# A change to a kernel

A Trainium2 kernel in raw Bass. Each change is traced through the code before it is run; then its result is given, and at the end why.

## The inputs

From the reference program:

~~~python
kernel_name = 'mk_adj_resnorm_d4_adj_r2_55eff1'
~~~

The reference program's inputs, by name, type and shape:

~~~text
x: float32 [128, 128, 256]
adj: float32 [128, 128, 128]
L0_gnn_W1: float32 [512, 256]
L0_gnn_b1: float32 [512]
L0_gnn_gamma: float32 [512]
L0_gnn_beta: float32 [512]
L0_gnn_W2: float32 [256, 512]
L0_gnn_b2: float32 [256]
L1_gnn_W: float32 [256, 512]
L2_gnn_W1: float32 [256, 256]
L2_gnn_b1: float32 [256]
L2_gnn_W2: float32 [256, 256]
L2_gnn_b2: float32 [256]
L2_gnn_W3: float32 [256, 256]
L2_gnn_b3: float32 [256]
L3_gnn_kernel: float32 [256, 256]
~~~

## The kernel

This version passes the check below. Parts that the changes do not touch are left out, as marked.

~~~python
from contextlib import ExitStack
import concourse.bass as bass
from concourse import mybir
F32 = mybir.dt.float32
F32R = mybir.dt.float32r
ALU = mybir.AluOpType
ACT = mybir.ActivationFunctionType
AX_X = mybir.AxisListType.X
LN_EPS = 1e-5
DEG_EPS = 1e-6
TINY = 1.1754944e-38
BANK = dict(R0=1, R1=0, Ax2=0, Tr=0, GP=4, H1=1, Gx=1, XAB=2, AXB=2, TK=2, H2=0, xT=4, P=4,
            H2W=6, H1W=6, G=(5, 7), AP3=7, Ax3=7, W2=2, BW=3)
BANKS = 8
BANK_OF = {
    ('G', 0): (2, 3), ('W2', 0): 0, ('Tr', 0): 1, ('G', 1): (4, 5), ('Gx', 0): 6, ('BW', 0): 7, ('R0', 0): 2,
    ('G', 2): (0, 1), ('Tr', 1): 3, ('R1', 0): 6, ('Gx', 1): 4, ('P', 0): 5, ('R0', 1): 2, ('Tr', 2): 4,
    ('R1', 1): 7, ('Gx', 2): 0, ('G', 3): (1, 2), ('P', 1): 5, ('GP', 0): 7, ('Tr', 3): 2, ('R1', 2): 3,
    ('xT', 0): 0, ('G', 4): (4, 5), ('XAB', 0): 6, ('GP', 1): 0, ('R0', 3): 3, ('AXB', 0): 4, ('P', 2): 6,
    ('Tr', 4): 1, ('xT', 1): 2, ('R1', 3): 3, ('XAB', 1): 4, ('P', 3): 2, ('H1', 0): 6, ('AXB', 1): 4,
    ('Gx', 4): 7, ('H1W', 0): 0, ('GP', 2): 6, ('H2', 0): 4, ('R0', 4): 5, ('R1', 4): 7, ('xT', 2): 1,
    ('G', 5): (2, 3), ('H2W', 0): 4, ('GP', 3): 6, ('H1', 1): 5, ('XAB', 2): 0, ('H1W', 1): 4, ('Tr', 5): 5,
    ('H2', 1): 7, ('P', 4): 0, ('H2W', 1): 4, ('Gx', 5): 2, ('Ax2', 2): 3, ('xT', 3): 5, ('TK', 0): 6,
    ('H1', 2): 2, ('XAB', 3): 3, ('GP', 4): 6, ('H1W', 2): 5, ('AXB', 3): 0, ('H2', 2): 2, ('TK', 1): 3,
    ('R0', 61): 5, ('G', 62): (6, 7), ('H2W', 58): 3, ('AP3', 58): 1, ('Tr', 62): 2, ('Ax2', 59): 5,
    ('xT', 60): 6, ('Gx', 62): 7, ('H1', 59): 3, ('XAB', 60): 4, ('R0', 62): 0, ('R1', 62): 1,
    ('G', 63): (6, 7), ('P', 61): 2, ('AXB', 60): 4, ('Gx', 63): 7, ('H2', 59): 1, ('P', 62): 2,
    ('GP', 61): 6, ('H2W', 59): 4, ('R0', 63): 5, ('Ax3', 58): 1, ('xT', 61): 7, ('R1', 63): 6,
    ('AP3', 59): 4, ('GP', 62): 5, ('H1', 60): 7, ('AXB', 61): 0, ('TK', 58): 6, ('P', 63): 2,
    ('H1W', 60): 4, ('H2', 60): 7, ('Ax2', 61): 6, ('Ax3', 59): 0, ('xT', 62): 1, ('H2W', 60): 4,
    ('H1', 61): 5, ('XAB', 62): 6, ('GP', 63): 2, ('AP3', 60): 3, ('TK', 59): 1, ('H1W', 61): 5,
# ... lines 32 to 36 left out
FIRST, LAST = 7, 62
MASKED = 60
def build(nc, x, adjT, w1T, w2T, wab, v1, v2, v3, wk, columns, rows, eye, out):
    NP, C, GP_, D = x.shape
# ... lines 41 to 43 left out
    with ExitStack() as ctx:
        def sb(name, shape, dt=F32):
            return ctx.enter_context(nc.sbuf_tensor(name, [C, *shape], dt))
        def hi_lo(name, shape):
            return [sb(f"{name}_hi", shape, F32R), sb(f"{name}_lo", shape, F32R)]
        def sem(name):
            return ctx.enter_context(nc.semaphore(name))
        psum = ctx.enter_context(nc.psum_tensor("psum", [C, BANKS, 512], F32))
        w2g = sb("w2g", [KH, D])
        w1T_s, w2c_s = hi_lo("w1T", [KD, DH]), hi_lo("w2c", [KH, D + 2])
        wab_s, wk_s = hi_lo("wab", [KD, 2 * D]), hi_lo("wk", [KD, D])
        v_s = [hi_lo(f"v{j}", [KD, D]) for j in range(3)]
        columns_s, rows_b = sb("columns", [3 * KH + 2 * KD]), sb("rows", [2, D])
        gamma_c, beta_c, b1_c = (columns_s[:, j * KH:(j + 1) * KH] for j in range(3))
        c1_c, c2_c = (columns_s[:, 3 * KH + j * KD:3 * KH + (j + 1) * KD] for j in range(2))
        b2half, c3_b = sb("b2half", [D]), rows_b[:, 1]
        beta_b, w2mean, betaW = sb("beta_b", [KH, C]), sb("w2mean", [D]), sb("betaW", [D])
        ones, ident = sb("ones", [C]), sb("ident", [C])
        eps_c = sb("eps_c", [1])
        RING = 4
        x_in = sb("x_in", [RING, 2, D])
        at_in = sb("at_in", [RING, 2, C])
        HT = sb("HT", [2, C], F32R)
        ht_count, be = sb("ht_count", [2]), sb("be", [2])
        be_inv, be_r, be_rest = sb("be_inv", [2]), sb("be_r", [2], F32R), sb("be_rest", [2])
        BH = sb("BH", [2, 2 * C + 2], F32R)
        dn_max, dn_inv, dinv = sb("dn_max", [2]), sb("dn_inv", [2]), sb("dinv", [2])
        Gl, Gd = sb("Gl", [2, C]), sb("Gd", [2, C])
        GT = [sb(f"GT{b}", [2, C]) for b in range(2)]
        GT_s = [hi_lo(f"GT{b}", [2, C]) for b in range(2)]
# ... lines 74 to 82 stand in the diff
        A = [hi_lo(f"A{b}", [2, C]) for b in range(RING)]
        A_f = [sb(f"A{b}_f", [2, C]) for b in range(RING)]
        degm, rdeg = sb("degm", [2]), sb("rdeg", [2])
        x1 = [sb(f"x1{b}", [2, D]) for b in range(2)]
        x1T = hi_lo("x1T", [KD, 2, C])
        xa, xbw = sb("xa", [2, D]), hi_lo("xbw", [2, D + 2])
        x2, x2c = sb("x2", [2, D]), [sb(f"x2c{b}", [2, D]) for b in range(2)]
        ax2 = hi_lo("ax2", [KD, 2, C])
        h1_f, h1_s, h1w = sb("h1_f", [KD, 2, C]), hi_lo("h1", [KD, 2, C]), sb("h1w", [2, D])
        h2_f, h2_s, h2w = sb("h2_f", [KD, 2, C]), hi_lo("h2", [KD, 2, C]), hi_lo("h2w", [2, D])
        x3 = sb("x3", [2, D])
        nz, nz_count, mask = sb("nz", [2, D]), sb("nz_count", [2]), sb("mask", [2])
        ax3 = hi_lo("ax3", [KD, 2, C])
        tk = sb("tk", [2, D])
        x4 = [sb(f"x4{b}", [2, D]) for b in range(2)]
        w1T_f = r_f[:].rearrange("p (k a) g c -> p k (a g c)", k=KD)
        wab_f = [h1_f[:].rearrange("p m g c -> p (m g c)"), h2_f[:].rearrange("p m g c -> p (m g c)")]
        v_f, wk_f = [x3[:], x4[0][:], x4[1][:]], tk[:]
        class Norm:
            def __init__(self, name, sums=True, lag=0, moments=None):
                if sums:
                    self.s = sb(f"{name}_s", [2, D])
                self.st, self.pad, self.lag = sb(f"{name}_st", [2, 6]), sb(f"{name}_pad", [1]), lag
                self.moments = sb(f"{name}_mv", [2, 2])
                if moments is not None:
                    self.in_psum = psum[:, moments, 0:4].rearrange("p (g t) -> p g t", g=2)
                self.std, self.rstd = sb(f"{name}_std", [2]), sb(f"{name}_rstd", [2])
                self.shift, self.shifted = sb(f"{name}_shift", [2]), sem(f"{name}_shifted")
                self.summed, self.stats = sem(f"{name}_summed"), sem(f"{name}_stats")
                self.varied, self.rooted = sem(f"{name}_varied"), sem(f"{name}_rooted")
                self.inverted, self.done = sem(f"{name}_inverted"), sem(f"{name}_done")
            def mv(self, p):
                return self.in_psum if self.lag and FIRST <= p + self.lag < LAST else self.moments
        n1, n2 = Norm("n1", sums=False), Norm("n2", lag=2, moments=BANK["H1W"])
        n3, n4 = Norm("n3", lag=4, moments=BANK["AP3"]), Norm("n4", lag=5, moments=BANK["H1"])
        w2T_f = [n3.s[:], n4.s[:]]
        eye_loaded, columns_loaded, rows_loaded, w2_loaded = (
            sem(s) for s in ("eye_loaded", "columns_loaded", "rows_loaded", "w2_loaded"))
        wab_loaded = [sem(f"wab_loaded{j}") for j in range(2)]
        v_loaded = [sem(f"v_loaded{j}") for j in range(4)]
        w1_loaded = [sem(f"w1_loaded{j}") for j in range(2)]
        table_loaded = sem("table_loaded")
        consts_step, beta_made, w1_hi, w1_lo, w2_scaled, w2_step = (
            sem(s) for s in ("consts_step", "beta_made", "w1_hi", "w1_lo", "w2_scaled", "w2_step"))
        betaW_made, wab_hi, wab_lo, v_hi, v_lo, b2_made = (
            sem(s) for s in ("betaW_made", "wab_hi", "wab_lo", "v_hi", "v_lo", "b2_made"))
        x_loaded, at_loaded = ([sem(f"{name}_loaded{j}") for j in range(RING)] for name in ("x", "at"))
        stored = [sem(f"stored{j}") for j in range(2)]
        pe_did = {s: sem(f"pe_{s}") for s in BANK}
        ht_made, ht_counted, be_max, be_made, be_hi, be_lo, bh_high, bh_made = (
            sem(s) for s in ("ht_made", "ht_counted", "be_max", "be_made", "be_hi", "be_lo", "bh_high", "bh_made"))
        dn_step, dinv_made, gl_made, gd_made = (sem(s) for s in ("dn_step", "dinv_made", "gl_made", "gd_made"))
        w_hi, w_lo, gt_made, gx_hi, gx_lo = (sem(s) for s in ("w_hi", "w_lo", "gt_made", "gx_hi", "gx_lo"))
# ... lines 136 to 143 stand in the diff
        gt_hi, gt_lo = sem("gt_hi"), sem("gt_lo")
        a_hi, a_lo, a_copied = sem("a_hi"), sem("a_lo"), sem("a_copied")
        x1T_hi, x1T_lo = sem("x1T_hi"), sem("x1T_lo")
        xa_out, xbw_hi, xbw_lo = sem("xa_out"), sem("xbw_hi"), sem("xbw_lo")
        agg_made = sem("agg_made")
        x2c_made = sem("x2c_made")
        ax2_hi, ax2_lo = sem("ax2_hi"), sem("ax2_lo")
        h1_relu, h1_hi, h1_lo, h1w_out = (sem(s) for s in ("h1_relu", "h1_hi", "h1_lo", "h1w_out"))
        h2_relu, h2_hi, h2_lo, h2w_hi, h2w_lo = (sem(s) for s in ("h2_relu", "h2_hi", "h2_lo", "h2w_hi", "h2w_lo"))
        x3_nz, mask_made = sem("x3_nz"), sem("mask_made")
        tk_masked = sem("tk_masked")
        ax3_hi, ax3_lo, tk_relu = sem("ax3_hi"), sem("ax3_lo"), sem("tk_relu")
        def begun(pair):
            return pair >= 0
        def upto(pair):
# ... lines 159 to 168 stand in the diff
            return ap.bitcast(F32)
        def bc(ap, shape, axis):
            return ap.unsqueeze(axis).to_broadcast(shape)
        def low(e, dst, src, signal):
            return e.tensor_tensor(dst[1][:], src, f(dst[0][:]), ALU.subtract).then_inc(signal, 1)
        def low_r(e, p, h):
            e.wait_ge(r_hi[h], upto(p))
            if begun(p - 1):
                e.wait_ge(pe_did["P"], upto(p - 1))
            half = slice(2 * h, 2 * h + 2)
            e.tensor_tensor(r_s[1][:, half], r_f[:, half], f(r_s[0][:, half]), ALU.subtract).then_inc(r_lo[h], 1)
        def add_squares(e, p):
            e.wait_ge(sq_made, upto(p))
            if begun(p - 1):
                e.wait_ge(sq_sum, upto(p - 1))
            e.tensor_tensor(sq2[:], sq[:, 0:2], sq[:, 2:4], ALU.add).then_inc(sq_half, 1)
        def sum_squares(e, p):
# ... lines 186 to 193 stand in the diff
            if begun(p - 1):
                e.wait_ge(pe_did["GP"], upto(p - 1))
            low(e, p_s, p_f[:], p_lo)
        def make_xb(e, p):
            e.wait_ge(b2_made, 1)
            e.wait_ge(x_loaded[p % RING], inputs(p))
            if begun(p - 1):
                e.wait_ge(n1.summed, upto(p - 1))
            e.tensor_tensor(xb[:], x_in[:, p % RING], bc(b2half[:], [C, 2, D], 1), ALU.add).then_inc(xb_made, 1)
        def low_A(e, p):
            e.wait_ge(a_hi, upto(p))
            if begun(p - 1):
                e.wait_ge(a_lo, upto(p - 1))
            low(e, A[p % RING], at_in[:, p % RING], a_lo)
        def low_h1(e, p):
            e.wait_ge(h1_hi, upto(p))
            low(e, h1_s, h1_f[:], h1_lo)
        def low_h2(e, p):
            e.wait_ge(h2_hi, upto(p))
            low(e, h2_s, h2_f[:], h2_lo)
        def sum_n4(e, p):
            if p >= MASKED:
                e.wait_ge(tk_relu, upto(p))
                e.wait_ge(n4.done, upto(p - 1))
                e.tensor_tensor(n4.s[:], tk[:], x3[:], ALU.add).then_inc(n4.summed, 1)
            else:
                e.wait_ge(tk_masked, upto(p))
                e.tensor_tensor(n4.s[:], n4.s[:], x3[:], ALU.add).then_inc(n4.summed, 1)
# ... lines 222 to 235 left out
            if begun(j - 1):
                e.wait_ge(v_lo, j)
            dst, src = ((v_s + [wk_s])[j], (v_f + [wk_f])[j])
            low(e, dst, src, v_lo)
        block = ctx.enter_context(nc.Block())
        @block.sync
        def _(sp):
            def load_at(p):
                sp.dma_start(at_in[:, p % RING], adjT[p]).then_inc(at_loaded[p % RING], 16)
            def load_x(p):
                sp.dma_start(x_in[:, p % RING], x[p]).then_inc(x_loaded[p % RING], 16)
            def input_free(p):
                sp.wait_ge(pe_did["Gx"], upto(p))
                sp.wait_ge(xb_made, upto(p))
                sp.wait_ge(pe_did["G"], upto(p))
                sp.wait_ge(w_lo, upto(p))
                sp.wait_ge(a_copied, upto(p))
                sp.wait_ge(a_lo, upto(p))
            def reload(p):
                input_free(p - RING)
                load_at(p)
                load_x(p)
# ... lines 258 to 274 stand in the diff
                half = slice(h * 2 * C, (h + 1) * 2 * C)
                sp.dma_start(w1T_f[:, :, half], w1T[:, :, half]).then_inc(w1_loaded[h], 16)
            def load_wab(kk):
                sp.dma_start(wab_f[kk], wab[:, kk]).then_inc(wab_loaded[kk], 16)
            def load_v(j):
                dst, src = ((v_f + [wk_f])[j], (v1, v2, v3, wk)[j])
                sp.dma_start(dst, src).then_inc(v_loaded[j], 16)
            def fill():
                load_at(0)
                sp.dma_start(columns_s[:], columns).then_inc(columns_loaded, 16)
                load_w2(1)
                load_at(1)
                load_w2(0)
                sp.dma_start(ident[:], eye).then_inc(eye_loaded, 16)
                load_w1(0)
                load_at(2)
                load_v(1)
                load_x(0)
                load_wab(0)
                load_at(3)
                load_w1(1)
                load_v(2)
                load_wab(1)
                load_v(0)
                load_x(3)
                load_x(2)
                sp.dma_start(rows_b[:], rows.partition_broadcast(C)).then_inc(rows_loaded, 16)
                load_x(1)
                load_v(3)
                reload(4)
                reload(5)
                reload(6)
                reload(7)
                store(0)
                reload(8)
                store(1)
# ... lines 311 to 318 stand in the diff
                body(n)
            for j in range(2):
                sp.wait_ge(stored[j], 16 * NP // 2)
        @block.tensor
        def _(pe):
            ALL = slice(None)
            def mm(o, a, b, start, stop):
                return pe.matmul(o, a, b, start=start, stop=stop)
            def early(o, terms, state, start=True):
                for t, ab in enumerate(terms):
                    a, b = ab
                    mm(o, a[0], b[0], start and t == 0, False)
                    mm(o, a[1 - state], b[state], False, False)
            def late(o, terms, state, stop=True):
                for t, ab in enumerate(terms):
                    a, b = ab
                    last = mm(o, a[state], b[1 - state], False, stop and t == len(terms) - 1)
                return last
            def part(s, *idx):
                return [s[0][idx], s[1][idx]]
            def cols(m):
                return slice(m * C, (m + 1) * C)
# ... lines 341 to 355 left out
            def Tr(p):
                if p == 0:
                    pe.wait_ge(eye_loaded, 16)
                pe.wait_ge(gd_made, upto(p))
                for g in range(2):
                    last = pe.transpose(psum[:, bank("Tr", p), cols(g)], Gd[:, g, :], ident[:])
# ... lines 362 to 365 left out
                propagate_T("Gx", p, x_in[:, p % RING], GT[p % 2])
            def R(p, h):
                if p == 0:
                    pe.wait_ge(w1_lo, h + 1)
                outs = [(psum[:, bank(f"R{h}", p), (m % 2) * 2 * C:(m % 2 + 1) * 2 * C],
                         [(part(w1T_s, ALL, kk, cols(m)), part(gx, ALL, kk)) for kk in range(KD)])
                        for m in (2 * h, 2 * h + 1)]
                pe.wait_ge(gx_hi, upto(p))
                for j, (o, terms) in enumerate(outs):
                    early(o, terms, 0)
                    if j == 0:
                        pe.wait_ge(gx_lo, upto(p))
                    last = late(o, terms, 0)
                last.then_inc(pe_did[f"R{h}"], 1)
            def P(p, h):
                if p == 0 and h == 0:
                    pe.wait_ge(w2_step, 4)
                outs = [(psum[:, bank("P", p) + g, 0:D + 2],
                         [(part(r_s, ALL, m, g), part(w2c_s, ALL, m)) for m in (2 * h, 2 * h + 1)]) for g in range(2)]
                pe.wait_ge(r_hi[h], upto(p))
                for o, terms in outs:
# ... lines 387 to 397 stand in the diff
            def GP(p):
                outs = [(psum[:, bank("GP", p), g * D:(g + 1) * D],
                         [(part(GT_s[p % 2], ALL, g), part(p_s, ALL, g))]) for g in range(2)]
                pe.wait_ge(p_hi, upto(p))
                pe.wait_ge(gt_lo, upto(p))
                for j, (o, terms) in enumerate(outs):
                    early(o, terms, 0)
                    if j == 0:
                        pe.wait_ge(p_lo, upto(p))
                    last = late(o, terms, 0)
                last.then_inc(pe_did["GP"], 1)
            def xT(p):
                pe.wait_ge(n1.done, upto(p))
                for m in range(KD):
                    for g in range(2):
                        last = pe.transpose(psum[:, bank("xT", p), (2 * m + g) * C:(2 * m + g + 1) * C],
                                            x1[p % 2][:, g, cols(m)], ident[:])
                last.then_inc(pe_did["xT"], 1)
            def XAB(p):
                if p == 0:
                    pe.wait_ge(wab_lo, 2)
# ... lines 419 to 421 left out
                for o, terms in outs:
                    early(o, terms, 1)
                pe.wait_ge(x1T_lo, upto(p))
                for o, terms in outs:
                    last = late(o, terms, 1)
                last.then_inc(pe_did["XAB"], 1)
            def AXB(p):
# ... lines 429 to 435 left out
                for o, terms in outs:
                    early(o, terms, 0)
                pe.wait_ge(xbw_lo, upto(p))
                for o, terms in outs:
                    last = late(o, terms, 0)
# ... lines 441 to 445 left out
            def H1(p):
# ... lines 447 to 452 left out
                for j, (o, terms) in enumerate(outs):
                    early(o, terms, 0)
                    if j == 0:
                        pe.wait_ge(ax2_lo, upto(p))
                    last = late(o, terms, 0)
                last.then_inc(pe_did["H1"], 1)
            def H1W(p):
# ... lines 460 to 463 left out
                for j, (o, terms) in enumerate(outs):
                    early(o, terms, 1)
                    if j == 0:
                        pe.wait_ge(h1_lo, upto(p))
                    last = late(o, terms, 1)
# ... lines 469 to 472 left out
            def H2W(p):
# ... lines 474 to 477 left out
                for j, (o, terms) in enumerate(outs):
                    early(o, terms, 1)
                    if j == 0:
                        pe.wait_ge(h2_lo, upto(p))
                    last = late(o, terms, 1)
                last.then_inc(pe_did["H2W"], 1)
            def AP3(p):
# ... lines 485 to 487 left out
                for j, (o, terms) in enumerate(outs):
                    early(o, terms, 0)
                    if j == 0:
                        pe.wait_ge(h2w_lo, upto(p))
                    last = late(o, terms, 0)
# ... lines 493 to 496 left out
            def TK(p):
# ... lines 498 to 501 left out
                for j, (o, terms) in enumerate(outs):
                    early(o, terms, 1)
                    if j == 0:
                        pe.wait_ge(ax3_lo, upto(p))
                    last = late(o, terms, 1)
# ... lines 507 to 521 left out
            def fill():
# ... lines 523 to 541 left out
                P(0, 0)
                pe.wait_ge(r_relu[0], 1)
                R(1, 0)
                P(0, 1)
                squares(0)
# ... lines 547 to 554 left out
                pe.wait_ge(p_made, 1)
                P(1, 0)
                pe.wait_ge(r_relu[1], 2)
                GP(0)
                pe.wait_ge(gd_made, 4)
                R(2, 0)
                P(1, 1)
                Tr(3)
                squares(1)
# ... lines 564 to 570 left out
                pe.wait_ge(p_made, 2)
# ... lines 572 to 575 left out
                GP(1)
# ... lines 577 to 581 left out
                P(2, 0)
                P(2, 1)
                pe.wait_ge(gx_lo, 4)
                Tr(4)
                squares(2)
# ... lines 587 to 596 left out
                P(3, 0)
                pe.wait_ge(p_made, 3)
# ... lines 599 to 601 left out
                P(3, 1)
# ... lines 603 to 605 left out
                GP(2)
                squares(3)
# ... lines 608 to 616 left out
                pe.wait_ge(p_made, 4)
# ... lines 618 to 621 left out
                GP(3)
# ... lines 623 to 638 left out
                P(4, 0)
                P(4, 1)
# ... lines 641 to 646 left out
                squares(4)
# ... lines 648 to 660 left out
                GP(4)
                pe.wait_ge(x1T_lo, 4)
                H1W(2)
                pe.wait_ge(p_made, 5)
# ... lines 665 to 690 left out
                P(5, 0)
                P(5, 1)
                squares(5)
# ... lines 694 to 704 left out
                pe.wait_ge(p_made, 6)
                GP(5)
                pe.wait_ge(n2.summed, 5)
                TK(2)
            def body(n):
                pe.wait_ge(gx_lo, n)
                R(n - 1, 0)
                pe.wait_ge(h2_relu, n - 3)
                R(n - 1, 1)
                pe.wait_ge(p_made, n - 1)
                pe.wait_ge(ax3_lo, n - 4)
                G(n)
                xT(n - 2)
                pe.wait_ge(h1w_out, n - 3)
                pe.wait_ge(n2.shifted, n - 2)
                H2W(n - 4)
                pe.wait_ge(r_relu[1], n)
                Ax2(n - 3)
                pe.wait_ge(tk_relu, n - 4)
                XAB(n - 2)
                pe.wait_ge(r_relu[0], n)
                H1(n - 3)
                pe.wait_ge(gd_made, n + 1)
                AP3(n - 4)
                pe.wait_ge(x1T_lo, n - 1)
# ... lines 730 to 735 stand in the diff
                pe.wait_ge(h2w_lo, n - 3)
                H1W(n - 3)
                Ax3(n - 4)
                pe.wait_ge(h1_relu, n - 2)
                pe.wait_ge(n4.shifted, n - 4)
# ... lines 741 to 750 stand in the diff
                pe.wait_ge(ax3_lo, 58)
                pe.wait_ge(h1w_out, 59)
                pe.wait_ge(n2.shifted, 60)
                G(62)
                pe.wait_ge(n2.summed, 60)
                H2W(58)
                pe.wait_ge(h2_relu, 59)
                R(61, 1)
                pe.wait_ge(gx_lo, 62)
                AP3(58)
                pe.wait_ge(tk_relu, 58)
                Tr(62)
                pe.wait_ge(r_relu[0], 62)
                Ax2(59)
                pe.wait_ge(gd_made, 63)
                xT(60)
                Gx(62)
                pe.wait_ge(h2w_lo, 59)
                H1(59)
                pe.wait_ge(ax2_lo, 60)
                pe.wait_ge(n1.done, 61)
                XAB(60)
# ... lines 773 to 781 left out
                P(61, 0)
                P(61, 1)
                squares(61)
# ... lines 785 to 792 left out
                pe.wait_ge(p_made, 62)
                P(62, 0)
                pe.wait_ge(h1w_out, 60)
                GP(61)
                P(62, 1)
# ... lines 798 to 800 left out
                squares(62)
# ... lines 802 to 811 left out
                pe.wait_ge(p_made, 63)
                XAB(61)
                pe.wait_ge(r_relu[0], 64)
                GP(62)
# ... lines 816 to 823 left out
                P(63, 0)
                pe.wait_ge(n3.summed, 60)
                H1W(60)
                P(63, 1)
# ... lines 828 to 834 left out
                squares(63)
# ... lines 836 to 842 left out
                pe.wait_ge(p_made, 64)
                GP(63)
# ... lines 845 to 904 left out
            for n in range(FIRST, LAST):
# ... lines 906 to 908 left out
        def _(act):
# ... lines 910 to 946 left out
            def round_r(p, h):
                act.wait_ge(r_relu[h], upto(p))
                if begun(p - 1):
                    act.wait_ge(pe_did["P"], upto(p - 1))
# ... lines 951 to 970 left out
            def round_GT(p):
                if begun(p - 2):
                    act.wait_ge(pe_did["GP"], upto(p - 2))
# ... lines 974 to 985 left out
            def round_p(p):
                act.wait_ge(p_made, upto(p))
                if begun(p - 1):
                    act.wait_ge(pe_did["GP"], upto(p - 1))
                copy(p_s[0][:], p_f[:]).then_inc(p_hi, 1)
            def square_mean(p):
                b = bank("P", p)
                act.wait_ge(pe_did["P"], upto(p))
                act.activation(h_mean2[:], psum[:, b:b + 2, D], ACT.Square, scale=1.0 / DH).then_inc(hm2, 1)
            def root_h(p):
                act.wait_ge(hve, upto(p))
                act.activation(h_std[:], h_veps[:], ACT.Sqrt).then_inc(hstd, 1)
# ... lines 998 to 1087 left out
            def fill():
# ... lines 1089 to 1120 left out
                root_h(0)
                relu_r(1, 1)
                round_p(0)
# ... lines 1124 to 1136 left out
                root_h(1)
                copy_GT(3)
                high_x1T(0)
                round_p(1)
# ... lines 1141 to 1161 left out
                root_h(2)
# ... lines 1163 to 1166 left out
                round_p(2)
# ... lines 1168 to 1178 left out
                root_h(3)
                round_h2(0)
                root(n1, 2)
                round_p(3)
# ... lines 1183 to 1214 left out
                root_h(4)
                relu_h1(2)
                round_p(4)
# ... lines 1218 to 1251 left out
                root_h(5)
                round_GT(6)
                make_x3(2)
                round_p(5)
# ... lines 1256 to 1263 left out
                relu_tk(2)
            def body(n):
                make_x2(n - 3)
                relu_r(n - 1, 0)
                relu_r(n - 1, 1)
                high_x1T(n - 2)
                round_r(n - 1, 0)
                high_h2w(n - 4)
                round_r(n - 1, 1)
                high_ax2(n - 3)
                square_r(n - 1)
                copy_A(n - 1)
                high_xbw(n - 2)
                copy_xa(n - 2)
                if n + 1 < NP:
                    round_weights(n + 1)
                relu_h1(n - 3)
                round_h1(n - 3)
                if n + 1 < NP:
                    round_inverse(n + 1)
                root(n3, n - 4)
# ... lines 1285 to 1296 stand in the diff
                root(n2, n - 2)
                make_x4(n - 5)
                root(n1, n - 1)
                relu_tk(n - 4)
            def drain():
                relu_r(61, 0)
                round_r(61, 0)
                high_h2w(58)
                make_x2(59)
                copy_GT(62)
                high_ax2(59)
                high_x1T(60)
                relu_r(61, 1)
                round_weights(63)
                round_r(61, 1)
                round_inverse(63)
                high_gx(62)
                relu_h1(59)
                square_r(61)
                relu_r(62, 0)
                round_GT(62)
                root(n3, 58)
# ... lines 1319 to 1323 left out
                root_h(61)
# ... lines 1325 to 1327 left out
                round_p(61)
# ... lines 1329 to 1341 left out
                root_h(62)
                relu_r(63, 0)
                high_x1T(61)
                round_p(62)
# ... lines 1346 to 1372 left out
                root_h(63)
                copy_A(63)
                high_h2w(60)
                round_p(63)
# ... lines 1377 to 1435 left out
            for n in range(FIRST, LAST):
# ... lines 1437 to 1439 left out
        def _(dve):
            def flat(b):
                return psum[:, b, 0:2 * D]
            def sum_in_psum(p, g):
                return psum[:, bank("GP", p), g * D:(g + 1) * D]
# ... lines 1445 to 1503 left out
            def count_nonzero(p):
# ... lines 1505 to 1507 left out
                for g in range(2):
                    last = dve.tensor_scalar(nz[:, g, :], x3[:, g, :], 0.0, 0.0, ALU.not_equal, ALU.add,
# ... lines 1510 to 1513 left out
            def scale_G(p):
# ... lines 1515 to 1518 left out
                dve.tensor_reduce(dn, psum[:, both, 2 * C:2 * C + 2], AX_X, ALU.add).then_inc(dn_step, 1)
# ... lines 1520 to 1526 left out
                dve.wait_ge(dinv_made, upto(p))
                if begun(p - 1):
                    dve.wait_ge(pe_did["Tr"], upto(p - 1))
                dve.tensor_tensor(Gl[:], psum[:, both, C:2 * C], bc(dinv[:], [C, 2, C], 2),
                                  ALU.mult).then_inc(gl_made, 1)
                dve.wait_ge(gl_made, upto(p))
                for g in range(2):
                    last = dve.scalar_tensor_tensor(out=Gd[:, g, :], in0=psum[:, b[g], 0:C],
                                                    scalar=dinv[:, g:g + 1], in1=Gl[:, g, :],
                                                    op0=ALU.mult, op1=ALU.add)
                last.then_inc(gd_made, 1)
            def count_edges(p):
                dve.wait_ge(at_loaded[p % RING], inputs(p))
                if begun(p - 1):
                    dve.wait_ge(pe_did["G"], upto(p - 1))
                dve.tensor_scalar(HT[:], at_in[:, p % RING], 0.0, None, ALU.not_equal).then_inc(ht_made, 1)
                dve.wait_ge(ht_made, upto(p))
                dve.tensor_reduce(ht_count[:], f(HT[:]), AX_X, ALU.add).then_inc(ht_counted, 1)
            def invert_edges(p):
                dve.wait_ge(ht_counted, upto(p))
                dve.tensor_scalar(be[:], ht_count[:], 1.0, None, ALU.max).then_inc(be_max, 1)
                dve.wait_ge(be_max, upto(p))
# ... lines 1549 to 1576 stand in the diff
                dve.scalar_tensor_tensor(out=h_veps[:], in0=h_var, scalar=LN_EPS,
                                         in1=eps_c[:].to_broadcast([C, 2]),
                                         op0=ALU.add, op1=ALU.max).then_inc(hve, 1)
            def make_p(p):
                b = bank("P", p)
                dve.wait_ge(hstd, upto(p))
                dve.reciprocal(h_rstd[:], h_std[:]).then_inc(hrstd, 1)
                if p == 0:
                    dve.wait_ge(betaW_made, 1)
                dve.wait_ge(hrstd, upto(p))
                if begun(p - 1):
                    dve.wait_ge(p_hi, upto(p - 1))
                    dve.wait_ge(p_lo, upto(p - 1))
                for g in range(2):
                    last = dve.scalar_tensor_tensor(out=p_f[:, g, :], in0=psum[:, b + g, 0:D],
                                                    scalar=h_rstd[:, g:g + 1], in1=betaW[:],
                                                    op0=ALU.mult, op1=ALU.add)
                last.then_inc(p_made, 1)
            def node_degree(p):
                b = bank("AXB", p)
                dve.wait_ge(pe_did["AXB"], upto(p))
                dve.tensor_scalar(degm[:], psum[:, b:b + 2, D], DEG_EPS, None, ALU.max).then_inc(deg_step, 1)
                dve.wait_ge(deg_step, 2 * p + 1)
                dve.reciprocal(rdeg[:], degm[:]).then_inc(deg_step, 1)
            def make_agg(p):
# ... lines 1602 to 1604 left out
                for g in range(2):
                    o = psum[:, b + g, 0:D]
                    last = dve.scalar_tensor_tensor(out=o, in0=o, scalar=rdeg[:, g:g + 1], in1=xa[:, g, :],
                                                    op0=ALU.mult, op1=ALU.add)
                last.then_inc(agg_made, 1)
            def sum_n2(p):
# ... lines 1611 to 1614 left out
                dve.scalar_tensor_tensor(out=n2.s[:], in0=psum[:, b:b + 2, 0:D], scalar=0.0, in1=x1[p % 2][:],
                                         op0=ALU.max, op1=ALU.add).then_inc(n2.summed, 1)
            def sum_n1(p):
                dve.wait_ge(pe_did["GP"], upto(p))
                dve.wait_ge(xb_made, upto(p))
                dve.scalar_tensor_tensor(out=flat(bank("GP", p)),
                                         in0=xb[:].rearrange("p g d -> p (g d)"), scalar=2.0,
                                         in1=flat(bank("GP", p)), op0=ALU.mult,
                                         op1=ALU.add).then_inc(n1.summed, 1)
            def sum_n3(p):
# ... lines 1625 to 1628 left out
                dve.tensor_tensor(n3.s[:].rearrange("p g d -> p (g d)"), flat(bank("AP3", p)),
                                  x2c[p % 2][:].rearrange("p g d -> p (g d)"), ALU.add).then_inc(n3.summed, 1)
# ... lines 1631 to 1661 left out
            def fill():
# ... lines 1663 to 1698 left out
                wide_var(0)
                low_wab(dve, 0)
                make_p(0)
                make_xb(dve, 0)
# ... lines 1703 to 1710 left out
                wide_var(1)
                make_p(1)
                low_x1T(0)
                scale_G(4)
                make_xb(dve, 1)
# ... lines 1716 to 1731 left out
                wide_var(2)
# ... lines 1733 to 1735 left out
                make_p(2)
# ... lines 1737 to 1739 left out
                low_p(dve, 2)
# ... lines 1741 to 1750 left out
                wide_var(3)
                stats(n1, 2)
                mean_var(n1, 2)
                make_p(3)
                make_x1(2)
                low_h2(dve, 0)
                low_p(dve, 3)
# ... lines 1758 to 1786 left out
                wide_var(4)
                low_ax2(2)
                low_x1T(3)
                make_p(4)
# ... lines 1791 to 1793 left out
                low_p(dve, 4)
# ... lines 1795 to 1830 left out
                wide_var(5)
                make_p(5)
                node_degree(4)
                make_agg(4)
                sum_n2(4)
                low_ax3(2)
                stats(n2, 4)
                low_gx(6)
                mean_var(n2, 4)
                sum_n1(5)
                stats(n1, 5)
                mean_var(n1, 5)
                invert(n2, 4)
                shift(n2, 4)
            def body(n):
                make_x1(n - 2)
                count_nonzero(n - 5)
                low_x1T(n - 2)
                low_h2w(n - 4)
                low_ax2(n - 3)
                scale_G(n)
# ... lines 1852 to 1858 stand in the diff
                stats(n4, n - 5)
                invert(n3, n - 4)
                dve.wait_ge(h1_relu, n - 2)
# ... lines 1862 to 1873 stand in the diff
                dve.wait_ge(h1w_out, n - 2)
                mean_var(n2, n - 2)
                sum_n1(n - 1)
                moments(n1, n - 1)
                invert_shift(n2, n - 2)
            def drain():
                scale_G(62)
                low_h2w(58)
                make_x1(60)
                count_nonzero(57)
                low_ax2(59)
                count_edges(63)
                sum_n3(58)
                invert_edges(63)
                low_x1T(60)
                stats(n3, 58)
                low_gx(62)
                make_xb(dve, 61)
                add_squares(dve, 61)
                mean_var(n3, 58)
                scale_G(63)
# ... lines 1895 to 1897 left out
                wide_var(61)
                make_p(61)
                shift(n3, 58)
                node_degree(60)
                low_p(dve, 61)
# ... lines 1903 to 1917 left out
                wide_var(62)
                low_h2w(59)
                make_p(62)
# ... lines 1921 to 1950 left out
                wide_var(63)
# ... lines 1952 to 1954 left out
                make_p(63)
# ... lines 1956 to 1958 left out
                low_p(dve, 63)
# ... lines 1960 to 2042 left out
            for n in range(FIRST, LAST):
# ... lines 2044 to 2046 left out
        def _(pool):
# ... lines 2048 to 2063 left out
            def low_GT(p):
                pool.wait_ge(gt_made, upto(p))
                pool.wait_ge(gt_hi, upto(p))
                if begun(p - 2):
                    pool.wait_ge(pe_did["GP"], upto(p - 2))
                low(pool, GT_s[p % 2], GT[p % 2][:], gt_lo)
            def make_x2c(p):
# ... lines 2071 to 2074 left out
                pool.tensor_tensor(x2c[p % 2][:], x2[:], bc(c3_b, [C, 2, D], 1), ALU.add).then_inc(x2c_made, 1)
# ... lines 2076 to 2081 left out
            def fill():
# ... lines 2083 to 2099 left out
                low_p(pool, 0)
# ... lines 2101 to 2109 left out
                low_p(pool, 1)
# ... lines 2111 to 2115 left out
                make_xb(pool, 2)
# ... lines 2117 to 2126 left out
                make_xb(pool, 3)
# ... lines 2128 to 2134 left out
                make_xb(pool, 4)
# ... lines 2136 to 2149 left out
                sum_squares(pool, 5)
                low_A(pool, 5)
                sum_n4(pool, 1)
                low_h1(pool, 3)
                split_weights(7)
                spread_high(7)
                spread_low(7)
                make_xb(pool, 5)
                low_GT(6)
                low_p(pool, 5)
                make_x2c(3)
                low_h2(pool, 3)
            def body(n):
                mask_tk(n - 5)
                low_r(pool, n - 1, 0)
                low_r(pool, n - 1, 1)
                add_squares(pool, n - 1)
                sum_squares(pool, n - 1)
                low_A(pool, n - 1)
                sum_n4(pool, n - 5)
                low_h1(pool, n - 3)
                if n + 1 < NP:
# ... lines 2172 to 2181 stand in the diff
                low_r(pool, 61, 1)
                mask_tk(57)
                split_weights(63)
                spread_high(63)
                spread_low(63)
                sum_n4(pool, 57)
                sum_squares(pool, 61)
                low_h1(pool, 59)
                low_GT(62)
                low_r(pool, 62, 0)
                low_r(pool, 62, 1)
                add_squares(pool, 62)
                make_xb(pool, 62)
                make_x2c(59)
                make_x2c(60)
                low_p(pool, 62)
                add_squares(pool, 63)
                make_xb(pool, 63)
                sum_squares(pool, 63)
                low_h1(pool, 60)
                low_GT(63)
                mask_tk(58)
# ... lines 2204 to 2213 left out
            for n in range(FIRST, LAST):
                body(n)
            drain()
def kernel(x, adj, L0_gnn_W1, L0_gnn_b1, L0_gnn_gamma, L0_gnn_beta, L0_gnn_W2, L0_gnn_b2, L1_gnn_W,
# ... lines 2218 to 2222 left out
    N, C, D = x.shape
# ... lines 2224 to 2242 left out
    args = [nc.dram_tensor(name, a.shape, mybir.dt.from_np(a.dtype), kind="ExternalInput").ap()
            for name, a in arrays.items()]
    out = nc.dram_tensor("out", (N // 2, C, 2, D), F32, kind="ExternalOutput").ap()
# ... lines 2246 to 2249 left out
~~~

## The check

Each version is built for the chip and then run in the instruction-level simulator with its race detector on. The run must end, and the outputs must be finite and agree with the reference within bounds. A version can fail by a data race, a semaphore race, a deadlock, NaN or inf, wrong values, a read of memory that it has not written, or a refusal by the build. The simulator fills memory that was never written with NaN and refuses most reads of bytes that still belong to an earlier tile.

## Change 1, to the kernel above

~~~diff
--- before.py
+++ after.py
@@ -74,9 +74,7 @@
         gx = hi_lo("gx", [KD, 2, C])
         r_f, r_s = sb("r_f", [KH, 2, C]), hi_lo("r", [KH, 2, C])
         sq, sq2, sq1 = sb("sq", [KH, 2, C]), sb("sq2", [2, 2, C]), sb("sq1", [2, C])
-        h_mean2 = sb("h_mean2", [2])
-        sq_t, sq_part, sq_cols, h_sq = sb("sq_t", [2, C]), sb("sq_part", [4, 2]), sb("sq_cols", [4, 2]), sb("h_sq", [2])
-        sq_rows = nc.dram_tensor("sq_rows", (C, 4, 2), F32, kind="Internal").ap()
+        h_mean2, h_sq = sb("h_mean2", [2]), sb("h_sq", [2])
         h_veps, h_std, h_rstd = sb("h_veps", [2]), sb("h_std", [2]), sb("h_rstd", [2])
         p_f, p_s = sb("p_f", [2, D]), hi_lo("p", [2, D])
         xb = sb("xb", [2, D])
@@ -136,8 +134,7 @@
         r_relu, r_hi = [sem(f"r_relu{j}") for j in range(2)], [sem(f"r_hi{j}") for j in range(2)]
         r_lo = [sem(f"r_lo{j}") for j in range(2)]
         sq_made, sq_half, sq_sum = sem("sq_made"), sem("sq_half"), sem("sq_sum")
-        sq_turned, sq_folded, sq_stored, sq_moved, sq_added = (
-            sem(s) for s in ("sq_turned", "sq_folded", "sq_stored", "sq_moved", "sq_added"))
+        sq_added = sem("sq_added")
         hm2, hv, hve, hstd, hrstd = (sem(s) for s in ("h_mean2", "h_var", "h_veps", "h_std", "h_rstd"))
         deg_step = sem("deg_step")
         p_made, p_hi, p_lo, xb_made = sem("p_made"), sem("p_hi"), sem("p_lo"), sem("xb_made")
@@ -159,10 +156,6 @@
             return min(pair, NP - 1) + 1
         def bank(stage, pair):
             return BANK_OF.get((stage, pair), BANK[stage])
-        def in_loop(pair, lag):
-            return FIRST <= pair + lag < LAST
-        def by_dma(pair):
-            return pair - FIRST + 2
         def inputs(p):
             return 16 * (p // RING + 1)
         def f(ap):
@@ -186,8 +179,6 @@
             e.wait_ge(sq_half, upto(p))
             if begun(p - 1):
                 e.wait_ge(pe_did["P"], upto(p - 1))
-            if in_loop(p - 1, 1):
-                e.wait_ge(sq_turned, by_dma(p - 1))
             e.tensor_tensor(sq1[:], sq2[:, 0], sq2[:, 1], ALU.add).then_inc(sq_sum, 1)
         def low_p(e, p):
             e.wait_ge(p_hi, upto(p))
@@ -258,17 +249,6 @@
             def store(p):
                 sp.wait_ge(n4.done, upto(p))
                 sp.dma_start(out[p], x4[p % 2][:]).then_inc(stored[p % 2], 16)
-            def move_squares(p):
-                sp.wait_ge(sq_folded, by_dma(p))
-                if in_loop(p - 1, 1):
-                    sp.wait_ge(sq_moved, 16 * by_dma(p - 1))
-                for a in range(4):
-                    sp.dma_start(sq_rows.rearrange("(b i) a g -> a i b g", b=4)[a],
-                                 sq_part[32 * a:32 * a + 32]).then_inc(sq_stored, 16)
-                sp.wait_ge(sq_stored, 64 * by_dma(p))
-                if in_loop(p - 1, 1):
-                    sp.wait_ge(sq_added, by_dma(p - 1))
-                sp.dma_start(sq_cols[:], sq_rows).then_inc(sq_moved, 16)
             def load_w2(h):
                 sp.dma_start(w2T_f[h], w2T[:, 2 * h:2 * h + 2]).then_inc(w2_loaded, 16)
             def load_w1(h):
@@ -311,8 +291,6 @@
             def body(n):
                 if n + 2 < NP:
                     reload(n + 2)
-                if n < LAST:
-                    move_squares(n - 1)
                 store(n - 5)
             fill()
             for n in range(FIRST, NP + 5):
@@ -387,11 +365,16 @@
                     early(o, terms, 1, start=h == 0)
                 pe.wait_ge(r_lo[h], upto(p))
                 for o, terms in outs:
-                    last = late(o, terms, 1, stop=h == 1)
-                if h == 1 and in_loop(p, 1):
-                    last.then_inc(pe_did["P"], 1)
+                    late(o, terms, 1, stop=h == 1)
             def squares(p):
                 pe.wait_ge(sq_sum, upto(p))
+                if p + 1 < LAST:
+                    if p == 0:
+                        pe.wait_ge(eye_loaded, 16)
+                    for g in range(2):
+                        last = pe.transpose(psum[:, bank("P", p) + g, 3 * C:4 * C], sq1[:, g, :], ident[:])
+                    last.then_inc(pe_did["P"], 1)
+                    return
                 for g in range(2):
                     last = mm(psum[:, bank("P", p) + g, D + 2:D + 3], sq1[:, g, :], ones[:, 0:1], True, True)
                 last.then_inc(pe_did["P"], 1)
@@ -730,6 +713,7 @@
                 pe.wait_ge(gd_made, n + 1)
                 P(n - 1, 0)
                 P(n - 1, 1)
+                squares(n - 1)
                 pe.wait_ge(ax2_lo, n - 2)
                 Tr(n)
                 AXB(n - 2)
@@ -741,10 +725,10 @@
                 Gx(n)
                 pe.wait_ge(gt_hi, n + 1)
                 H2(n - 3)
+                pe.wait_ge(p_made, n)
+                GP(n - 1)
                 pe.wait_ge(n2.summed, n - 1)
                 TK(n - 4)
-                pe.wait_ge(p_made, n)
-                GP(n - 1)
             def drain():
                 pe.wait_ge(p_made, 61)
                 R(61, 0)
@@ -1285,12 +1269,12 @@
                 root(n4, n - 5)
                 square_mean(n - 1)
                 copy_GT(n)
+                root_h(n - 1)
                 round_GT(n)
                 make_x3(n - 4)
+                round_p(n - 1)
                 copy_h1w(n - 3)
-                root_h(n - 1)
                 high_ax3(n - 4)
-                round_p(n - 1)
                 high_gx(n)
                 relu_h2(n - 3)
                 round_h2(n - 3)
@@ -1549,28 +1533,21 @@
                 if begun(p - 1):
                     dve.wait_ge(bh_made, upto(p - 1))
                 dve.reciprocal(be_inv[:], be[:]).then_inc(be_made, 1)
-            def turn_squares(p):
-                dve.wait_ge(sq_sum, upto(p))
-                if in_loop(p - 1, 1):
-                    dve.wait_ge(sq_folded, by_dma(p - 1))
-                dve.transpose(sq_t[:].rearrange("p g c -> p (g c)"), sq1[:].rearrange("p g c -> p (g c)")).then_inc(sq_turned, 1)
-                dve.wait_ge(sq_turned, by_dma(p))
-                if in_loop(p - 1, 1):
-                    dve.wait_ge(sq_stored, 64 * by_dma(p - 1))
-                dve.tensor_reduce(sq_part[:].rearrange("p b g -> p g b"),
-                                  sq_t[:].rearrange("p g (b j) -> p g b j", b=4), AX_X, ALU.add).then_inc(sq_folded, 1)
-            def fold_columns(p):
-                dve.wait_ge(sq_moved, 16 * by_dma(p))
+            def add_columns(p):
+                b = bank("P", p)
+                dve.wait_ge(pe_did["P"], upto(p))
+                dve.wait_ge(hm2, upto(p))
                 if begun(p - 1):
                     dve.wait_ge(hv, upto(p - 1))
-                dve.tensor_reduce(h_sq[:], sq_cols[:].rearrange("p a g -> p g a"), AX_X, ALU.add).then_inc(sq_added, 1)
+                dve.tensor_reduce(h_sq[:], psum[:, b:b + 2, 3 * C:4 * C], AX_X, ALU.add).then_inc(sq_added, 1)
             def wide_var(p):
-                if in_loop(p, 1):
-                    dve.wait_ge(sq_added, by_dma(p))
                 b = bank("P", p)
+                if p + 1 < LAST:
+                    add_columns(p)
+                    dve.wait_ge(sq_added, upto(p))
                 h_var = psum[:, b:b + 2, D + 4]
                 dve.wait_ge(hm2, upto(p))
-                dve.scalar_tensor_tensor(out=h_var, in0=h_sq[:] if in_loop(p, 1) else psum[:, b:b + 2, D + 2],
+                dve.scalar_tensor_tensor(out=h_var, in0=h_sq[:] if p + 1 < LAST else psum[:, b:b + 2, D + 2],
                                          scalar=1.0 / DH,
                                          in1=h_mean2[:], op0=ALU.mult, op1=ALU.subtract).then_inc(hv, 1)
                 dve.wait_ge(hv, upto(p))
@@ -1852,7 +1829,6 @@
                 if n + 1 < NP:
                     count_edges(n + 1)
                     invert_edges(n + 1)
-                turn_squares(n - 1)
                 low_xbw(n - 2)
                 sum_n3(n - 4)
                 moments(n3, n - 4)
@@ -1862,12 +1838,11 @@
                 mean_var(n4, n - 5)
                 shift(n3, n - 4)
                 invert_shift(n4, n - 5)
+                wide_var(n - 1)
+                make_p(n - 1)
                 node_degree(n - 2)
                 make_agg(n - 2)
-                fold_columns(n - 1)
-                wide_var(n - 1)
                 sum_n2(n - 2)
-                make_p(n - 1)
                 low_ax3(n - 4)
                 stats(n2, n - 2)
                 low_gx(n)
@@ -2172,10 +2147,10 @@
                     split_weights(n + 1)
                     spread_high(n + 1)
                     spread_low(n + 1)
+                make_xb(pool, n - 1)
                 low_GT(n)
-                make_xb(pool, n - 1)
+                low_p(pool, n - 1)
                 make_x2c(n - 3)
-                low_p(pool, n - 1)
                 low_h2(pool, n - 3)
             def drain():
                 low_r(pool, 61, 0)
~~~

### Trace

1. Hunks in order.
- SBUF: drops `sq_t`, `sq_part`, `sq_cols` and DRAM `sq_rows`; keeps `h_mean2`, `h_sq`.
- Semaphores: drops `sq_turned`, `sq_folded`, `sq_stored`, `sq_moved`; keeps `sq_added`.
- Helpers `in_loop`, `by_dma` go.
- `sum_squares` loses its wait on `sq_turned`.
- SP loses `move_squares` and its call.
- PE: `P` no longer increments `pe_did["P"]`; `squares` transposes `sq1` into columns 3C:4C of banks P and P+1 for p+1 < LAST.
- PE body: `squares(n - 1)` added after `P`; `GP(n - 1)` moves before `TK(n - 4)`.
- ACT body: `root_h` and `round_p` move earlier.
- DVE: `turn_squares`, `fold_columns` replaced by `add_columns`; `wide_var` takes `h_sq` for p+1 < LAST.
- DVE body: `wide_var`, `make_p` move before `node_degree`.
- Pool body: `make_xb` before `low_GT`, `low_p` before `make_x2c`.

2. Are the counts of `pe_did["P"]` still one per pair? Fill calls `squares(0)` to `squares(5)`. Body runs n = 7..61, so `squares(6)` to `squares(60)`. Drain calls 61, 62, 63. Pair 60 has 61 < 62 and transposes; pair 61 has 62 < 62 false and takes the `ones` matmul. Each branch increments once: 64 in all. Waiters use `upto(p)` = p+1, so the count fits.

3. Do reader and writer choose the same branch? `wide_var` tests `p + 1 < LAST`, the same test as `squares`. Pairs 0..60 read `h_sq`, and 61..63 read column D+2. These agree, including the fill, where the change also applies.

4. Is the value right? `sq1` is [hidden partition, g, node], already folded over the four chunks by `sq2` and `sq1`. Its transpose gives [node, hidden], and the DVE reduce along X gives one sum per node and g, out shape [C,2] in `h_sq`. Scale 1/DH is unchanged. The matmul with `ones` gave the same sum.

5. Is the transpose legal? Input, identity and output are F32, and 128 columns × 4 bytes from byte 1536 end at byte 2048, inside one bank. The slice needs D+5 ≤ 3C to miss `h_var`. `x1[..][:, g, cols(m)]` over KD chunks makes D = KD·C, and `xT` puts 2·KD·C columns in one bank of 512, so KD ≤ 2 and D ≤ 256. Then D+4 is at most 260 and 384 is clear of it. An fp32 transpose may clear the bank's has_written bits. `P(p, 1)` has stop at h == 1 and is earlier in the PE queue, so nothing accumulates afterwards in that bank. The skill's PSUM page says only bits are cleared, not data.

6. Does the transpose collide in a bank? Banks are 4 and 5 in the loop. The bank-4 predecessor is `xT(n-2)`, drained by the wait `x1T_lo, n - 1`. The bank-5 predecessor is `G(n)`, drained by `gd_made, n + 1`. ACT `square_mean` waits `pe_did["P"]` n, which now comes after the last transpose. `add_columns` waits P and then `hm2`, so DVE and ACT do not read the bank together. `GP(n-1)` overwrites bank 4 only after `p_made, n`; `G(n+1)` takes bank 5 later in the PE queue, behind the same wait. In the fill, P(0) uses banks 5 and 6 by `BANK_OF`. The old `squares` wrote those same two banks, so the change widens the columns but adds no bank. `BANK_OF` gives them to neighbours too, such as `('P', 1): 5`; whether all of those are ordered rests partly on the left-out fill lines.

7. `sq1` overwritten while PE reads it? `sum_squares(p)` waits `pe_did["P"]` for p-1, incremented on the second transpose; MATMULs finish in program order by the tensor page. The lost `sq_turned` wait guarded only the removed DVE transpose. `ident` is loaded: p == 0 waits `eye_loaded`.

8. `h_sq`: written with `sq_added`, then `wide_var` waits `sq_added, upto(p)`, which covers the same-engine read-after-write. Rewrite at p waits `hv` of p-1, whose instruction is the reader. `sq_added` reaches p+1 for p = 0..60, with one increment each. Every semaphore dropped has no printed user left.

9. `h_std`, `h_rstd`, `p_f` with the new order? `root_h(p)` waits `hve` p+1, issued by DVE after `make_p(p-1)`, whose second part had waited `hrstd`. ACT's `round_p(p-1)` precedes `root_h(p)` and waits `p_made`, so the overwrite of `h_rstd` at p, after `hstd`, follows its old readers. `p_f` is guarded by waits on `p_hi` and `p_lo`.

10. Deadlock at n = 7? PE reaches `squares(6)` and needs `sq_sum` 7: Pool runs `low_r`, `add_squares(6)`, `sum_squares(6)`, needing ACT `round_r` and `square_r(6)`, all before `square_mean(6)`, and P count 6 from `squares(5)`. Closed. DVE before `wide_var(6)` needs AP3(3), ACT `high_xbw`, `relu_h1(4)` and the n3 and n4 roots, all before `square_mean` in ACT order. ACT `root(n4, 2)` needs `mean_var(n4, 2)`, which precedes `wide_var`. Closed.

11. ACT then waits `copy_GT(7)` on `Tr(7)`, which PE issues after `squares(6)` with only `ax2_lo` 5 (DVE, earlier) between. `root_h(6)` needs `hve`, and DVE needs only P and `hm2`. `round_GT(7)` waits GP count 6, from `GP(5)` in the fill. `make_x3(3)` has left-out waits; its n3 shift precedes `wide_var` on DVE. `round_p(6)` needs `p_made` 7, which needs `hstd` from `root_h(6)`, earlier on ACT. Closed.

12. `copy_h1w(4)` now follows `round_p(6)`. If `H2(4)` needs `h1w_out`, PE stands at H2 until then. `p_made` 7 needs nothing from PE after `squares(6)` except `Tr(7)` through ACT's order, and perhaps inputs to `make_x3`. No loop. PE then waits `p_made` 7 and runs `GP(6)`, needing `p_hi` (ACT `round_p`), `gt_lo` 7 (Pool in the fill) and `p_lo` 7. Pool's `low_p(6)` sits behind `make_xb(6)`, needing `n1.summed` 6 from the fill, and `low_GT(7)`, needing `gt_hi` 8 from `round_GT(7)`. Neither needs GP(6). `TK(3)` afterwards needs `ax3_hi`/`ax3_lo`; `low_ax3(3)` follows `sum_n2(5)`, which needs AXB, already issued. Closed.

13. A middle trip n = 30: P(29), squares(29) at count 30, Tr(30), GP(29) after `p_made` 30; waits repeat with the same lags. Last trip n = 61: `squares(60)` is a transpose, `GP(60)` waits 61, and drain opens with `p_made, 61`, satisfied. `R0` of 61 in bank 5 is behind that wait.

14. Does moving `TK` after `GP` lose a guard? TK writes bank 2, still behind `n2.summed, n - 1`. The next XAB in bank 2 waits `tk_relu`. GP writes bank 4 and is covered by its own wait. DVE's `sum_n2` after `make_p` touches banks 2 and 3 only. Pool's `make_xb` holds its own waits; `make_x2c` later feeds only `sum_n3` of the next trip, as far as the printed lines show.

15. Do the removed SP waits guard anything else? `reload` has `input_free`, and `store` waits `n4.done`. Nothing else leaned on them. SBUF use shrinks.

16. Weighing: no fault was found. The riskiest new access is the transpose into columns 384:512 of banks 4 and 5, closed for its readers by `dve.wait_ge(hm2, upto(p))` after the P wait and for overwriting by `pe.wait_ge(p_made, n)`. The remaining doubt is in left-out fill lines and hidden waits. The forecast is a pass.

Verdict before the run: it passes the check (chance of passing: 90 in 100).

### Result

The version passed the check. It also gave the right result on a Trainium2 chip.

## Why change 1 passed

A near version failed with a data race:

~~~text
PsumBankConflict: PSUM bank conflict (core 0): Activation READ(psum) and the earlier DVE READ(psum) both use PSUM bank 5, partitions 0-31, and nothing orders them: the earlier instruction is DVE instruction #67 and engine Activation is only synchronized with DVE instructions through #58.
Prior Instruction I-21308 : DVE TensorReduce wait:S[pe_P]>=1 out=[dt.float32@h_sq_set:[[2, 128], [1, 2]]] in=[dt.float32@psum_set+2944:[[4096, 128], [512, 2], [1, 128]]] op=AluOpType.add axis=AxisListType.X  update:S[sq_added]++1
[cut]
~~~

From that version to this one:

~~~diff
--- before.py
+++ after.py
@@ -1537,4 +1537,5 @@
                 b = bank("P", p)
                 dve.wait_ge(pe_did["P"], upto(p))
+                dve.wait_ge(hm2, upto(p))
                 if begun(p - 1):
                     dve.wait_ge(hv, upto(p - 1))
~~~

The likeliest break was bank sharing between ScalarE and VectorE. In `square_mean`, ACT reads column `D` of banks b and b+1 once `pe_did["P"]` is up. The new `add_columns` has DVE reduce columns `3 * C:4 * C` of the same two banks after the same PE count. The columns are disjoint and both are reads, but the bank is shared. The added `dve.wait_ge(hm2, upto(p))` stands before the `tensor_reduce`, and `square_mean` increments `hm2` on completion, so ACT's read is over first.

The near version lacks only that line. Its message names a DVE TensorReduce with `wait:S[pe_P]>=1` writing `h_sq`, input at element 2944 = 5 × 512 + 384. That is column 3C of bank 5, pair 0, and `BANK_OF` has `('P', 0): 5`. The other party is an unordered Activation read, which is likely `square_mean(0)`, since the message cuts before naming it. The `hm2` wait in `wide_var` comes only after the reduce. The old fill path read the bank only behind that wait.

The deciding rule is in the message and on the Trainium skill's PSUM page: two engines must not access one bank × quadrant together, reads against reads included. The page reports wrong data and an error on the chip. The near version on a chip: not run.

The trace in hindsight. The forecast was right. Step 6 decided it: `add_columns` waits P and then `hm2`, so DVE and ACT do not read the bank together, and step 16 names the same line. The near version's conflict confirms the need for it.

Recounts hold: 64 P increments, 61 on `sq_added`, bytes 1536 to 2048, D+4 at most 260.



Step 6 left fill neighbours of banks 5 and 6 open, and steps 11 and 12 left hidden waits of `make_x3` and `H2` open; step 14's banks for `sum_n2` rest on a left-out line. The clean run settles these for the simulator, and the chip run gave the right result.

To carry over. When a VectorE read of PSUM is moved or added, find every ScalarE access to the same bank, above all those that the same PE count releases, disjoint columns and plain reads included, and check that a completion wait orders the two: either VectorE's, standing before the new read rather than only before a later instruction, or ScalarE's on that read, standing before its own access.
